# A change to a kernel

A Trainium2 kernel in raw Bass. Each change is traced through the code before it is run; then its result is given, and at the end why.

## The inputs

From the reference program:

~~~python
kernel_name = 'mk_metaformer_d1_conv_nchw256_r4_5e6be4'
~~~

The reference program's inputs, by name, type and shape:

~~~text
x: float32 [8, 64, 16, 16]
L0_conv_w_qkv: float32 [192, 64]
L0_conv_w_dw: float32 [192, 1, 5, 5]
L0_conv_w_pw: float32 [24, 8, 8]
L0_conv_w_proj: float32 [64, 128]
L0_conv_bn_gamma: float32 [64]
L0_conv_bn_beta: float32 [64]
L0_conv_bn_mean: float32 [64]
L0_conv_bn_var: float32 [64]
L0_ffn_Wg: float32 [64, 8]
L0_ffn_bg: float32 [8]
L0_ffn_W1: float32 [8, 64, 256]
L0_ffn_b1: float32 [8, 256]
L0_ffn_W2: float32 [8, 256, 64]
L0_ffn_b2: float32 [8, 64]
~~~

## The kernel

This version passes the check below. Parts that the changes do not touch are left out, as marked.

~~~python
from contextlib import ExitStack
import concourse.bass as bass
from concourse import mybir
import numpy as np
F32 = mybir.dt.float32
F32R = mybir.dt.float32r
ALU = mybir.AluOpType
ACT = mybir.ActivationFunctionType
AX = mybir.AxisListType
B, C, H, W = 8, 64, 16, 16
N = H * W
G, I = 24, 8
QKV = G * I
DY = DX = 5
PAD = DY // 2
HEADS = 16
HD = HEADS * I
HH = HD // 2
KW = HH + 1
NW = HD + HEADS
E, HID, KC = 8, 256, 2
PAIRS = B // 2
PARTS = 2
OF_PART = PAIRS // PARTS
TILES = 4
PT = TILES * 128
LN_C_EPS, LN_T_EPS, BN_EPS, ATT_EPS = 1e-6, 1e-5, 1e-5, 1e-15
C_HEAD = 0
C_PAR = C_HEAD + HEADS
C_IOTA = C_PAR + 2
C_OWN = C_IOTA + E
C_BEFORE = C_OWN + 1
C_END = C_BEFORE + 1
LOW = 64
SPAN = 11
BLOCK = 4
SHIFTS = 8
LATE_SIZE = 4608
# ... lines 39 to 51 left out
def build(nc, x, w_qkv, w_dw, w_pw, w_proj, vectors, wg, w1, b1, w2, b2, consts, select, out):
    ctx = ExitStack()
    with ctx:
        def sb(name, shape, dt=F32):
            return ctx.enter_context(nc.sbuf_tensor(name, shape, dt))
        def sem(name):
            return ctx.enter_context(nc.semaphore(name))
        X = sb("X", [128, 4 * N])
        CEN = sb("CEN", [128, 128])
        IDT = sb("IDT", [128, 128])
        CST = sb("CST", [128, C_END])
        SEL = sb("SEL", [DX * I, SPAN * I])
        WD = sb("WD", [DX * I, G * DY])
        PW = sb("PW", [128, G, I])
        WQ = sb("WQ", [128, QKV])
        WQC = sb("WQC", [128, QKV])
        WARM = sb("WARM", [128, 128])
        WP = sb("WP", [128, C])
        VEC = sb("VEC", [128, 4 * C + E])
        WG = sb("WG", [128, E])
# ... lines 72 to 75 left out
        INV = sb("INV", [128, 2, C])
        BIAS = sb("BIAS", [128, C])
        HALF = sb("HALF", [128, C])
        EULER = sb("EULER", [128, 16])
        EPS1 = sb("EPS1", [128, 1])
        WPS = sb("WPS", [128, 2, C])
        WPM = sb("WPM", [128, 1])
        WGS = sb("WGS", [128, 2, E], F32R)
        WT = sb("WT", [2 * OF_PART * E, PARTS, N])
        W1H, W1L = sb("W1H", [128, E * HID], F32R), sb("W1L", [128, E * HID], F32R)
        PWQ = sb("PWQ", [128, 3, 2, I])
        RS = sb("RS", [128, SHIFTS, 2 * 3 * DY])
        BANDS = sb("BANDS", [128, 3 * 2 * DY, SHIFTS * I])
        SUM = sb("SUM", [128, 64])
        LATE = sb("LATE", [128, LATE_SIZE])
        XP = sb("XP", [128, 4 * N])
        WY = sb("WY", [128, 4, N])
        STATS = sb("STATS", [128, 16, 6])
        VAR1 = sb("VAR1", [128, 4, 16])
        DEV1 = sb("DEV1", [128, 16])
        NWT = sb("NWT", [128, 3, 16])
        R1 = sb("R1", [128, 8, 2])
        MS = sb("MS", [128, 16, 3 * HD])
        MSQ = sb("MSQ", [128, PAIRS, 3, 8, BLOCK, I])
        HEADWISE = sb("HEADWISE", [128, 3 * 2 * 640 + 2 * 4 * 512])
        QP = HEADWISE[:, 0:3840].rearrange("p (q g s j t) -> p q g s j t", q=3, g=2, s=PAIRS, j=5)
        CV = HEADWISE[:, 3840:].rearrange("p (n r t) -> p n r t", n=2, r=4)
        XB = sb("XB", [128, 2, 16, C])
        XBM = sb("XBM", [128, 16])
        SQ2 = sb("SQ2", [128, 2, TILES, C + 1])
        KR = sb("KR", [128, PAIRS, 4, HD])
        VM = sb("VM", [128, PAIRS, 2, 4, 2, KW])
        KV = sb("KV", [128, 2, 2, NW])
        DEN = sb("DEN", [128, 2, TILES, HEADS])
        SM = sb("SM", [128, PAIRS, 2, TILES])
        XS = sb("XS", [128, PAIRS, PT], F32R)
        PLACE = sb("PLACE", [128, 16, E], mybir.dt.uint32)
        GAP = sb("GAP", [128, 5, 16])
        WDN = sb("WDN", [128, 2, PAIRS, 2, E])
        taken = [0]
        def late(*dims):
            first = taken[0]
            taken[0] += int(np.prod(dims))
            assert taken[0] <= LATE_SIZE
            names = " ".join("abcde"[:len(dims)])
            return LATE[:, first:taken[0]].rearrange(f"p ({names}) -> p {names}", **dict(zip("abcde", dims)))
        HRING, IN_MS = 16, 12
        SIZE_H, SIZE_W = (HRING - IN_MS) * PT, 2 * E * N
        hidden_more = HEADWISE[:, 0:SIZE_H].rearrange("p (a b) -> p a b", b=PT)
        WB = HEADWISE[:, SIZE_H:SIZE_H + SIZE_W].rearrange("p (a b c) -> p a b c", a=2, b=E)
        X2 = HEADWISE[:, SIZE_H + SIZE_W:SIZE_H + SIZE_W + 8 * 2 * C].rearrange("p (a b c) -> p a b c", a=8, b=2)
        XC2 = HEADWISE[:, SIZE_H + SIZE_W + 8 * 2 * C:SIZE_H + SIZE_W + 12 * 2 * C].rearrange("p (a b c) -> p a b c", a=2, c=C)
        QT = late(2, 2, N)
        ATT = late(2, TILES, HD)
        ATTT = late(2, PT)
        XHL = late(2, TILES, 2, C)
        LOGITS = late(16, E)
        LARGEST = late(16, E)
        ONEHOT = late(2, 16, E)
        def hidden(n):
            slot = n % HRING
            return MS[:, :, :].rearrange("p j c -> p (j c)")[:, PT * slot:PT * slot + PT] if slot < IN_MS \
                else hidden_more[:, slot - IN_MS, :]
        WH = W1[:, 0:2 * PT].rearrange("p (k t) -> p k t", k=2)
        outs = XP[:, :].rearrange("p (s n) -> p s n", s=PAIRS)
        PAR = CST[:, C_PAR:C_PAR + 2]
        PS = ctx.enter_context(nc.psum_tensor("PS", [128, 8, 512], F32))
        SOFTMAX_PARTS = slice(0, OF_PART * TILES), slice(OF_PART * TILES, PAIRS * TILES)
        STATS_BANKS, WQC_BANK, WARM_BANK = (0, 1, 6, 2), 7, 7
        WARM_UPS, WARM_UPS_BEFORE_QKV, WARM_UPS_BEFORE_CONV, TILE_BANKS = 3, 6, 4, (7, 5)
        RS_BANK = 3
        XT_BANKS = (5, 1)
        QKV_BANKS = (0, 1), (2, 6), (3, 4), (5, 7)
        TURNED_BANKS = (0, 1), (2, 6), (3, 4)
        CONV_BANKS = (5, 7, 0, 1), (6, 2, 3, 4)
        BACK_BANKS, BACK_Q_BANKS = (0, 7, 5, 1), (3, 4)
        CHAIN_BANK = (6, 0, 2, 4)
        H_FEW, H_MANY, FEW = (6, 7), (0, 1, 6, 7), 6
        Y_BANKS, LAST_Y_BANKS = (2, 3, 4), (2, 3, 4, 5, 6, 7, 0, 1)
        TOKEN_BANK = 5
        GATE_BANKS = 1, 4
        QUAD = 4
        WEIGHTED, ADDED_BY_POOL = 6, 4
        x_in, dw_in = [sem("x_in_0"), sem("x_in_1")], sem("dw_in")
        cst_in, sel_in, pw_in, wq_in = sem("cst_in"), sem("sel_in"), sem("pw_in"), sem("wq_in")
        ones_made, ident_made, centre_made = sem("ones_made"), sem("ident_made"), sem("centre_made")
# ... lines 162 to 165 left out
        pwq_made, zeros_set = sem("pwq_made"), sem("zeros_set")
        rs_ready, rs_copied = sem("rs_ready"), sem("rs_copied")
        tokens_up, stats_done = sem("tokens_up"), sem("stats_done")
        wqc_ready, wqc_copied = sem("wqc_ready"), sem("wqc_copied")
        xp_v, xp_s, xp_p = sem("xp_v"), sem("xp_s"), sem("xp_p")
        var_ready, dev1_ready, r1_ready = sem("var_ready"), sem("dev1_ready"), sem("r1_ready")
        qkv_ready, scaled_v, scaled_s = sem("qkv_ready"), sem("scaled_v"), sem("scaled_s")
        heads_turned, qp_v, qp_s = sem("heads_turned"), sem("qp_v"), sem("qp_s")
        band_p, conv_ready, cv_v, cv_s = sem("band_p"), sem("conv_ready"), sem("cv_v"), sem("cv_s")
        back_turned, q_turned, q_first, q_v, q_s = sem("back_turned"), sem("q_turned"), sem("q_first"), sem("q_v"), sem("q_s")
        xt_ready, xb_ready = sem("xt_ready"), sem("xb_ready")
        bn_guarded, inv_ready, wps_ready = sem("bn_guarded"), sem("inv_ready"), sem("wps_ready")
        w_high, w_low = sem("w_high"), sem("w_low")
        ones_set, k_first, v_first = sem("ones_set"), sem("k_first"), sem("v_first")
        second_by_v, second_by_s, sum_made = sem("second_by_v"), sem("second_by_s"), sem("sum_made")
        sq2_wanted, sq2_ready = sem("sq2_wanted"), sem("sq2_ready")
        v2_ready, r2_ready = sem("v2_ready"), sem("r2_ready")
        xh_ready, hi_ready = sem("xh_ready"), sem("hi_ready")
        a_filled, a_read = ([sem(f"a_{k}{s}") for s in range(PAIRS)] for k in ("filled", "read"))
        b_filled, b_read = ([sem(f"b_{k}{s}") for s in range(PAIRS)] for k in ("filled", "read"))
        A_KV, A_NUM, A_ATTT, A_XT = 1, 2, 3, 4
        B_QT, B_NUM, B_PROJ = 1, 2, 3
        gate_ready, gate_read = sem("gate_ready"), sem("gate_read")
        gap_ready, exp_ready, wdn_ready = sem("gap_ready"), sem("exp_ready"), sem("wdn_ready")
# ... lines 190 to 195 left out
        def in_token_order(k, first, last):
            pixels = slice(first, last)
            return (XP[:, 512 * k:512 * k + 512].rearrange("p (r q t) -> p r q t", q=4, r=4)[:, pixels],
                    X[:, 512 * k:512 * k + 512].rearrange("p (t q r) -> p r q t", q=4, r=4)[:, pixels])
        def pixel(j, rows):
            return XP[rows, 128 * j:128 * j + 128]
        def qkv_heads(j, h):
            pair, xr = divmod(j, 4)
            return (MSQ[:, 2 * h + pair, :, :, (xr + 2) % 4, :].rearrange("p q h i -> p h q i"),
                    PS[:, QKV_BANKS[j // 2][h], QKV * (j % 2):QKV * (j % 2) + QKV]
                    .rearrange("p (h q i) -> p h q i", q=3, i=I))
        def first_half(s, q):
            return MSQ[:, s, q].rearrange("p h x i -> p x h i")
        def h_bank(n):
            return H_FEW[n % 2] if n < FEW else H_MANY[(n - FEW) % 4]
        def h_before(n):
            return max((m for m in range(n) if h_bank(m) == h_bank(n)), default=None)
        def second_half(s, kind):
            return PS[:, BACK_BANKS[s], :].rearrange("p (x k c) -> p k x c", k=2, x=4)[:, kind]
        def second_of_q(s):
            half, k = divmod(s, 2)
            return PS[:, BACK_Q_BANKS[k], 256 * half:256 * half + 256].rearrange("p (x c) -> p x c", x=4)
        def head_columns(n, g):
            return PS[:, TURNED_BANKS[n][g], :].rearrange("p (s t) -> p s t", s=PAIRS)
        def blocks(n, g, first):
            return QP[:, 2 - n, g, :, first:first + 4, :].rearrange("p s j t -> p s (j t)")
        def masked_v(s, b):
            return (VM[:, s, 0, :, b, 0:HH].rearrange("p x (h i) -> p x h i", h=8), first_half(s, 2), PAR[:, b:b + 1])
        def y_part(s, e):
            bank, at = (LAST_Y_BANKS[min(e, WEIGHTED)], 0) if s == PAIRS - 1 else (Y_BANKS[(E * s + e) // 2 % 3], N * (e % 2))
            return bank, at, at + N
        def band_factors(q, g):
            return (BANDS[:, DY * (2 * q + g):DY * (2 * q + g) + DY, :]
                    .rearrange("p d (x o) -> p d x o", o=I),
                    RS[:, :, 3 * DY * g + DY * q:3 * DY * g + DY * q + DY].rearrange("p x d -> p d x").unsqueeze(3)
                    .broadcast_to([128, DY, SHIFTS, I]),
                    PWQ[:, q, g, :].unsqueeze(1).unsqueeze(1).broadcast_to([128, DY, SHIFTS, I]))
        spread = nc.dram_tensor("spread_dram", (PAIRS, 2 * E, N), F32, kind="Internal").ap()
        block = ctx.enter_context(nc.Block())
        @block.sync
        def _(sp):
# ... lines 237 to 251 left out
            for h in range(2):
                sp.dma_start(B2[C * h:C * h + C, :], b2).then_inc(b2_in, 16)
            def write_weights(part):
                sp.wait_ge(wt_read, part + 1)
                sp.dma_start(spread[OF_PART * part:OF_PART * (part + 1)].rearrange("s r n -> (s r) n"),
                             WT[:, part, :]).then_inc(wt_out, 16)
                sp.wait_ge(wt_out, 16 * (part + 1))
            def spread_weights(s):
                if s >= 2:
# ... lines 261 to 268 left out
            def spread_over_hidden():
                sp.wait_ge(w_low, 3)
                for k in range(2):
                    sp.dma_start(WH[:, k, :].rearrange("p (b n) -> p b n", b=2),
                                 spread[PAIRS - 1].rearrange("(b e) n -> e b n", b=2)[WEIGHTED + k].unsqueeze(0)
                                 .broadcast_to([128, 2, N])).then_inc(wh_in, 16)
            def store(s):
                sp.wait_ge(out_ready, s + 1)
                sp.dma_start(out[2 * s:2 * s + 2].rearrange("b c y x -> (b c) (y x)"), outs[:, s, :]).then_inc(stored, 16)
# ... lines 278 to 290 left out
        def _(pool):
            pool.memset(WARM[:, :], 0.0).then_inc(warm_set, 1)
            pool.memset(IDT[:, :], 1.0).then_inc(ones_made, 1)
            pool.wait_ge(ones_made, 1)
            pool.affine_select(out=IDT[:, :], in_=IDT[:, :], pattern=[[1, 128]], compare_op=ALU.is_equal, fill=0.0,
                               base=0, channel_multiplier=-1).then_inc(ident_made, 1)
            pool.memset(CEN[:, :], 0.0).then_inc(ones_made, 1)
            pool.wait_ge(ones_made, 2)
# ... lines 299 to 301 left out
            pool.wait_ge(ones_made, 4)
            pool.affine_select(out=CEN[:, :], in_=CEN[:, :], pattern=[[1, 128]], compare_op=ALU.not_equal,
                               fill=1.0 - 1.0 / C, base=0, channel_multiplier=-1).then_inc(centre_made, 1)
            pool.memset(EPS1[:, :], LN_C_EPS).then_inc(pads_set, 1)
            pool.memset(HALF[:, :], -0.5).then_inc(pads_set, 1)
            pool.memset(EULER[:, :], float(np.e)).then_inc(pads_set, 1)
            pool.memset(SQ2[:, :, :, C:C + 1], LN_T_EPS).then_inc(pads_set, 1)
            pool.memset(KV[:, :, :, :], 0.0).then_inc(pads_set, 1)
            pool.wait_ge(pads_set, 5)
            pool.wait_ge(ident_made, 1)
            pool.tensor_tensor(SUM[:, :], IDT[:, 0:64], IDT[:, 64:128], ALU.add).then_inc(sum_made, 1)
            for k in range(2):
                pool.wait_ge(x_in[k], 16)
                pool.tensor_copy(*in_token_order(k, 2 - k, 3 - k)).then_inc(xp_p, 1)
            pool.memset(QP[:, :, :, :, 4, :].rearrange("p q g s t -> p (q g s) t"), 0.0).then_inc(zeros_set, 1)
            pool.wait_ge(cst_in, 16)
            pool.tensor_copy(VM[:, :, :, :, :, HH].rearrange("p s h r b -> p (s h r) b"),
                             PAR.unsqueeze(1).broadcast_to([128, 8 * PAIRS, 2])).then_inc(ones_set, 1)
            pool.wait_ge(pw_in, 16)
            pool.wait_ge(ones_set, 1)
# ... lines 322 to 331 left out
            pool.wait_ge(vec_in, 16)
            pool.tensor_scalar(INV[:, 0, :], VEC[:, 3 * C:4 * C], BN_EPS, None, ALU.add).then_inc(bn_guarded, 1)
            pool.wait_ge(bn_guarded, 1)
            pool.tensor_tensor(INV[:, 1, 0:C // 2], INV[:, 0, 0:C // 2], HALF[:, 0:C // 2], ALU.pow).then_inc(inv_ready, 1)
# ... lines 336 to 338 left out
            for s in range(PAIRS):
                for x in (0, 2):
                    pool.tensor_copy(MS[:, 4 * s + x:4 * s + x + 2, 0:HH].rearrange("p x (h i) -> p x h i", h=8),
                                     first_half(s, 0)[:, 2 - x:4 - x]).then_inc(q_first, 1)
            def deviation(s):
                pool.wait_ge(v2_ready, s + 1)
                pool.tensor_tensor(SM[:, s, 1, :], SM[:, s, 0, :], HALF[:, 0:TILES], ALU.pow).then_inc(r2_ready, 1)
            def exponential(part):
                tiles = SOFTMAX_PARTS[part]
                pool.wait_ge(gap_ready, part + 1)
                pool.tensor_tensor(GAP[:, 1, tiles], EULER[:, tiles], GAP[:, 0, tiles], ALU.pow).then_inc(exp_ready, 1)
            deviation(0)
# ... lines 351 to 357 left out
            for e in range(ADDED_BY_POOL):
                pool.wait_ge(y_read, E * s + e + 1)
                if e >= 1:
                    pool.wait_ge(added, e)
                pool.tensor_tensor(outs[:, s, :], outs[:, s, :], WY[:, e % 4, :], ALU.add).then_inc(added, 1)
        @block.scalar
        def _(act):
# ... lines 365 to 367 left out
            act.wait_ge(x_in[0], 16)
            act.activation(*in_token_order(0, 3, 4), ACT.Copy).then_inc(xp_s, 1)
            act.wait_ge(x_in[1], 16)
            act.activation(*in_token_order(1, 2, 4), ACT.Copy).then_inc(xp_s, 1)
            def scale_qkv(j, h):
                act.wait_ge(qkv_ready, j // 2 + 1)
                to, of = qkv_heads(j, h)
                act.activation(to, of, ACT.Copy, scale=R1[:, j, h:h + 1]).then_inc(scaled_s, 1)
            def copy_rs():
                act.wait_ge(rs_ready, 1)
                act.activation(RS[:, :, :].rearrange("p x d -> p (x d)"), PS[:, RS_BANK, 0:SHIFTS * 2 * 3 * DY], ACT.Copy)\
                    .then_inc(rs_copied, 1)
            act.wait_ge(wqc_ready, 1)
            act.activation(WQC[:, :], PS[:, WQC_BANK, 0:QKV], ACT.Copy).then_inc(wqc_copied, 1)
            copy_rs()
            act.wait_ge(var_ready, 1)
# ... lines 384 to 388 left out
            def place_own(n, g):
                act.wait_ge(heads_turned, 2 * n + g + 1)
                act.activation(blocks(n, g, 0), head_columns(n, g), ACT.Copy, scale=CST[:, C_OWN:C_OWN + 1]).then_inc(qp_s, 1)
            def take_conv(n):
                for r in (2, 3):
                    act.wait_ge(conv_ready, 4 * n + r + 1)
                    act.activation(CV[:, n, r, :], PS[:, CONV_BANKS[n][r], :], ACT.Copy).then_inc(cv_s, 1)
            def split_high():
                act.preload_act_table(ACT.Gelu)
                act.wait_ge(w1_in, 64)
                act.activation(W1H[:, :], W1[:, :], ACT.Copy).then_inc(w_high, 1)
                act.activation(WGS[:, 0, :], WG[:, :], ACT.Copy).then_inc(w_high, 1)
            def first_k(s):
                act.activation(KR[:, s, :, 0:HH].rearrange("p x (h i) -> p x h i", h=8), first_half(s, 1), ACT.Relu)\
                    .then_inc(k_first, 1)
            def second_heads(s):
                act.wait_ge(back_turned, s + 1)
                for b in range(2):
                    act.activation(VM[:, s, 1, :, b, 0:HH], second_half(s, 0), ACT.Copy, scale=PAR[:, b:b + 1])
                act.activation(KR[:, s, :, HH:HD], second_half(s, 1), ACT.Relu).then_inc(second_by_s, 1)
            act.wait_ge(cst_in, 16)
            for n in range(3):
                place_own(n, 0)
                place_own(n, 1)
            act.wait_ge(scaled_v, 8)
            act.wait_ge(scaled_s, 8)
            for s in range(PAIRS):
                first_k(s)
            split_high()
            take_conv(0)
            second_heads(2)
            second_heads(3)
            take_conv(1)
            def relu_qt(s):
                act.wait_ge(b_filled[s], B_QT)
                if s >= 2:
                    act.wait_ge(b_filled[s - 2], B_NUM)
                for b in range(2):
                    i = act.activation(
                        QT[:, s % 2, b, :].rearrange("p (y q r) -> p r q y", q=4, r=4),
                        PS[:, CHAIN_BANK[s] + 1, :].rearrange("p (r q b y) -> p b r q y", r=4, q=4, b=2)[:, b],
                        ACT.Relu)
                i.then_inc(b_read[s], 1)
            def copy_attt(s):
                act.wait_ge(a_filled[s], A_ATTT)
                if s >= 2:
                    act.wait_ge(b_filled[s - 2], B_PROJ)
                act.activation(ATTT[:, s % 2, :], PS[:, CHAIN_BANK[s], :], ACT.Copy).then_inc(a_read[s], 1)
            def square_xc(s):
                act.wait_ge(sq2_wanted, s + 1)
                if s >= 2:
                    act.wait_ge(v2_ready, s - 1)
                act.activation(SQ2[:, s % 2, :, 0:C], XC2[:, s % 2], ACT.Square, scale=C ** -0.5).then_inc(sq2_ready, 1)
            def copy_xs(s):
                act.wait_ge(a_filled[s], A_XT)
                act.activation(XS[:, s, :], PS[:, CHAIN_BANK[s], :], ACT.Copy).then_inc(a_read[s], 1)
            def read_tokens(s):
                act.wait_ge(turned, s + 1)
                if s % OF_PART == 0:
                    act.activation(WT[:, s // OF_PART, :], PS[0:2 * OF_PART * E, TOKEN_BANK, N:2 * N], ACT.Copy)\
                        .then_inc(wt_read, 1)
                act.activation(outs[:, s, :], PS[:, TOKEN_BANK, 0:N], ACT.Copy).then_inc(tokens_read, 1)
            def gelu(s, e):
                for k in range(KC * e, KC * e + KC):
                    n = KC * E * s + k
                    act.wait_ge(h_ready, n + 1)
                    if n >= HRING:
                        act.wait_ge(w2_done, (n - HRING) // KC + 1)
                    act.activation(hidden(n), PS[:, h_bank(n), :], ACT.Gelu, bias=B1[:, k:k + 1]).then_inc(gelu_done, 1)
            act.wait_ge(b1_in, 16)
            def second_q(s):
                act.wait_ge(q_turned, s % 2 + 1)
                act.activation(MS[:, 4 * s:4 * s + 4, HH:HD], second_of_q(s), ACT.Copy).then_inc(q_s, 1)
            second_q(0)
            second_q(2)
            relu_qt(0)
            relu_qt(1)
            copy_attt(0)
            relu_qt(2)
            relu_qt(3)
            square_xc(0)
            copy_attt(1)
            copy_attt(2)
            square_xc(1)
# ... lines 473 to 498 left out
        def _(dve):
            chain = [0]
            def link(i):
                chain[0] += 1
                i.then_inc(v_chain, 1)
                dve.wait_ge(v_chain, chain[0])
            def order_tokens(k):
                dve.wait_ge(x_in[k], 16)
                dve.tensor_copy(*in_token_order(k, 0, 2 - k)).then_inc(xp_v, 1)
            def statistics(k):
                for jp in (2 * k, 2 * k + 1):
                    dve.wait_ge(tokens_up, jp + 1)
                    for n in range(4):
                        i = dve.bn_stats(STATS[:, 4 * jp + n, :], PS[:, STATS_BANKS[jp], C * n:C * n + C])
                i.then_inc(stats_done, 1)
# ... lines 514 to 522 left out
            dve.scalar_tensor_tensor(out=VAR1[:, 3, :], in0=VAR1[:, 1, :], scalar=1.0 / C, in1=VAR1[:, 2, :],
                                     op0=ALU.mult, op1=ALU.add).then_inc(var_ready, 1)
            dve.wait_ge(var_ready, 1)
            dve.wait_ge(dev1_ready, 1)
# ... lines 527 to 531 left out
            dve.scalar_tensor_tensor(out=R1[:, :, :].rearrange("p j h -> p (j h)"), in0=NWT[:, 2, :], scalar=1.5,
                                     in1=NWT[:, 0, :], op0=ALU.add, op1=ALU.mult).then_inc(r1_ready, 1)
            dve.wait_ge(r1_ready, 1)
            def scale_qkv(j):
                dve.wait_ge(qkv_ready, j // 2 + 1)
                to, of = qkv_heads(j, 0)
                dve.tensor_scalar(to, of, R1[:, j, 0:1], None, ALU.mult).then_inc(scaled_v, 1)
            for j in range(8):
                scale_qkv(j)
            def place_before(n, g):
                dve.wait_ge(qp_s, 2 * n + g + 1)
                dve.wait_ge(zeros_set, 1)
                dve.scalar_tensor_tensor(out=blocks(n, g, 1), in0=head_columns(n, g), scalar=CST[:, C_BEFORE:C_BEFORE + 1],
                                         in1=blocks(n, g, 1), op0=ALU.mult, op1=ALU.add).then_inc(qp_v, 1)
            def take_conv(n):
                for r in (0, 1):
                    dve.wait_ge(conv_ready, 4 * n + r + 1)
                    dve.tensor_copy(CV[:, n, r, :], PS[:, CONV_BANKS[n][r], :]).then_inc(cv_v, 1)
            def split_low(part):
                cols = slice(E * HID // 2 * part, E * HID // 2 * (part + 1))
                dve.tensor_tensor(W1L[:, cols], W1[:, cols], W1H[:, cols].bitcast(F32), ALU.subtract).then_inc(w_low, 1)
            def first_v(s):
                for b in range(2):
                    dve.tensor_scalar(*masked_v(s, b), None, ALU.mult).then_inc(v_first, 1)
            def second_heads(s):
                dve.wait_ge(back_turned, s + 1)
                for b in range(2):
                    dve.tensor_scalar(VM[:, s, 1, :, b, 0:HH], second_half(s, 0), PAR[:, b:b + 1], None, ALU.mult)
                dve.tensor_scalar(KR[:, s, :, HH:HD], second_half(s, 1), 0.0, None, ALU.max).then_inc(second_by_v, 1)
            def second_q(s):
                dve.wait_ge(q_turned, s % 2 + 1)
                dve.tensor_copy(MS[:, 4 * s:4 * s + 4, HH:HD], second_of_q(s)).then_inc(q_v, 1)
            def normalisation():
                dve.wait_ge(inv_ready, 2)
                dve.wait_ge(vec_in, 16)
                dve.wait_ge(wp_in, 16)
                link(dve.tensor_tensor(INV[:, 0, :], INV[:, 1, :], VEC[:, 0:C], ALU.mult))
                link(dve.tensor_tensor(BIAS[:, :], VEC[:, 2 * C:3 * C], INV[:, 0, :], ALU.mult))
                link(dve.tensor_tensor(BIAS[:, :], VEC[:, C:2 * C], BIAS[:, :], ALU.subtract))
                link(dve.tensor_tensor(WPS[:, 0, :], WP[:, :], INV[:, 0, :], ALU.mult))
                link(dve.tensor_reduce(WPM[:, :], WPS[:, 0, :], AX.X, ALU.add))
                dve.scalar_tensor_tensor(out=WPS[:, 1, :], in0=WPM[:, :].broadcast_to([128, C]), scalar=-1.0 / C,
                                         in1=WPS[:, 0, :], op0=ALU.mult, op1=ALU.add).then_inc(wps_ready, 1)
            def residual():
                for k in range(2):
                    dve.wait_ge(xt_ready, k + 1)
                    i = dve.tensor_tensor(
                        XB[:, 0, :, :].rearrange("p (h t) c -> p t h c", h=2)[:, 4 * k:4 * k + 4],
                        PS[:, XT_BANKS[k], :].rearrange("p (t h c) -> p t h c", t=4, h=2),
                        BIAS[:, :].unsqueeze(1).unsqueeze(1).broadcast_to([128, 4, 2, C]), ALU.add)
                    i.then_inc(xb_ready, 1)
            def centred_residual():
                dve.wait_ge(xb_ready, 2)
                link(dve.tensor_reduce(XBM[:, :], XB[:, 0, :, :], AX.X, ALU.add))
                link(dve.scalar_tensor_tensor(out=XB[:, 1, :, :], in0=XBM[:, :].unsqueeze(2).broadcast_to([128, 16, C]),
                                              scalar=-1.0 / C, in1=XB[:, 0, :, :], op0=ALU.mult, op1=ALU.add))
# ... lines 588 to 590 left out
                place_before(n, 1)
            dve.wait_ge(scaled_s, 8)
            for s in range(PAIRS):
                first_v(s)
            dve.wait_ge(w_high, 2)
            split_low(0)
            split_low(1)
            dve.tensor_tensor(WGS[:, 1, :], WG[:, :], WGS[:, 0, :].bitcast(F32), ALU.subtract).then_inc(w_low, 1)
            take_conv(0)
            second_heads(0)
            second_heads(1)
            normalisation()
            take_conv(1)
            residual()
            def read_kv(s):
                dve.wait_ge(a_filled[s], A_KV)
                if s >= 2:
                    dve.wait_ge(b_filled[s - 2], B_NUM)
                kv = PS[:, CHAIN_BANK[s], 0:2 * KW].rearrange("p (b v) -> p b v", b=2)
                own = CST[:, C_HEAD:C_HEAD + HEADS].unsqueeze(1)
                for half in range(2):
                    rows, heads = slice(HH * half, HH * half + HH), slice(8 * half, 8 * half + 8)
                    dve.tensor_tensor(KV[rows, s % 2, :, rows].rearrange("p b (h v) -> p b h v", v=I),
                                      kv[rows, :, 0:HH].rearrange("p b (h v) -> p b h v", v=I),
                                      own[rows, :, heads].unsqueeze(3).broadcast_to([HH, 2, 8, I]), ALU.mult)
                dve.tensor_tensor(KV[:, s % 2, :, HD:NW], kv[:, :, HH:KW].broadcast_to([128, 2, HEADS]),
                                  own.broadcast_to([128, 2, HEADS]), ALU.mult).then_inc(a_read[s], 1)
            def attend(s):
                dve.wait_ge(a_filled[s], A_NUM)
                dve.wait_ge(b_filled[s], B_NUM)
                nd = PS[:, CHAIN_BANK[s]:CHAIN_BANK[s] + 2, 0:2 * NW].rearrange("p k (t v) -> p k t v", t=2)
                link(dve.tensor_scalar(DEN[:, 0, :, :].rearrange("p (k t) h -> p k t h", k=2), nd[:, :, :, HD:NW],
                                       ATT_EPS, None, ALU.add))
                link(dve.reciprocal(DEN[:, 1, :, :].rearrange("p t h -> p (t h)"),
                                    DEN[:, 0, :, :].rearrange("p t h -> p (t h)")))
                if s >= 2:
                    dve.wait_ge(a_filled[s - 2], A_ATTT)
                for k, read in enumerate((a_read[s], b_read[s])):
                    dve.tensor_tensor(
                        ATT[:, s % 2, 2 * k:2 * k + 2, :].rearrange("p t (h v) -> p t h v", v=I),
                        nd[:, k, :, 0:HD].rearrange("p t (h v) -> p t h v", v=I),
                        DEN[:, 1, 2 * k:2 * k + 2, :].unsqueeze(3).broadcast_to([128, 2, HEADS, I]), ALU.mult)\
                        .then_inc(read, 1)
            def projected(s):
                return PS[:, CHAIN_BANK[s] + 1, :].rearrange("p (t k c) -> p k t c", t=TILES, k=2)
            def centre(s):
                dve.wait_ge(b_filled[s], B_PROJ)
                if s >= 2:
                    dve.wait_ge(xh_ready, s - 1)
                dve.tensor_tensor(XC2[:, s % 2], projected(s)[:, 1], XB[:, 1, TILES * s:TILES * s + TILES, :], ALU.add)\
                    .then_inc(sq2_wanted, 1)
            def whole(s):
                dve.tensor_tensor(X2[:, 2 * s:2 * s + 2].rearrange("p h b c -> p b h c"),
                                  projected(s)[:, 0].rearrange("p (b h) c -> p b h c", b=2),
                                  XB[:, 0, TILES * s:TILES * s + TILES, :].rearrange("p (b h) c -> p b h c", b=2),
                                  ALU.add).then_inc(b_read[s], 1)
            def variance(s):
                dve.wait_ge(sq2_ready, s + 1)
                dve.tensor_reduce(SM[:, s, 0, :], SQ2[:, s % 2], AX.X, ALU.add).then_inc(v2_ready, 1)
            def scale(s):
                dve.wait_ge(r2_ready, s + 1)
                dve.wait_ge(sq2_wanted, s + 1)
                if s >= 2:
                    dve.wait_ge(a_filled[s - 2], A_XT)
                dve.tensor_tensor(XHL[:, s % 2, :, 0, :].bitcast(F32R), XC2[:, s % 2],
                                  SM[:, s, 1, :].unsqueeze(2).broadcast_to([128, TILES, C]), ALU.mult).then_inc(hi_ready, 1)
            def low(s):
                dve.wait_ge(hi_ready, s + 1)
                for t in range(TILES):
                    i = dve.scalar_tensor_tensor(out=XHL[:, s % 2, t, 1, :].bitcast(F32R), in0=XC2[:, s % 2, t],
                                                 scalar=SM[:, s, 1, t:t + 1], in1=XHL[:, s % 2, t, 0, :],
                                                 op0=ALU.mult, op1=ALU.subtract)
                i.then_inc(xh_ready, 1)
            def read_gates(part):
                tiles = SOFTMAX_PARTS[part]
                count = tiles.stop - tiles.start
                dve.wait_ge(gate_ready, part + 1)
                logits = LOGITS[:, tiles, :]
                of = PS[:, GATE_BANKS[part], 0:2 * E * count].rearrange("p (t k e) -> p k t e", k=2, e=E)
                link(dve.tensor_tensor(logits, of[:, 0], VEC[:, 4 * C:4 * C + E].unsqueeze(1)
                                       .broadcast_to([128, count, E]), ALU.add))
                dve.tensor_tensor(logits, of[:, 1], logits, ALU.add).then_inc(gate_read, 1)
                dve.wait_ge(gate_read, part + 1)
            def gaps(part):
                tiles = SOFTMAX_PARTS[part]
                for t in range(tiles.start, tiles.stop):
                    i = dve.max(LARGEST[:, t, :], LOGITS[:, t, :])
                link(i)
                dve.tensor_tensor(GAP[:, 0, tiles], LARGEST[:, tiles, 1], LARGEST[:, tiles, 0],
                                  ALU.subtract).then_inc(gap_ready, 1)
            def places(part):
                tiles = SOFTMAX_PARTS[part]
                for t in range(tiles.start, tiles.stop):
# ... lines 684 to 689 left out
                link(i)
            def softmax(part):
                tiles, pairs = SOFTMAX_PARTS[part], slice(OF_PART * part, OF_PART * (part + 1))
                O1, O2 = ONEHOT[:, 0, tiles], ONEHOT[:, 1, tiles]
                ex, dn, q1, q2 = (GAP[:, k, tiles] for k in (1, 2, 3, 4))
                def wide(v):
                    return v.unsqueeze(2).broadcast_to([128, tiles.stop - tiles.start, E])
                dve.wait_ge(exp_ready, part + 1)
                link(dve.tensor_scalar(dn, ex, 1.0, None, ALU.add))
                link(dve.reciprocal(q1, dn))
# ... lines 700 to 716 left out
                def weigh(e):
                    bank, at, end = y_part(s, e)
                    dve.scalar_tensor_tensor(out=WY[:, e % 4, :], in0=PS[:, bank, at:end],
                                             scalar=B2[:, e:e + 1], in1=WB[:, s % 2, e, :], op0=ALU.add, op1=ALU.mult)\
                        .then_inc(y_read, 1)
# ... lines 722 to 733 left out
            def weigh_hidden(e):
                dve.wait_ge(wh_in, 32)
                for k in range(KC):
                    n = KC * (E * (PAIRS - 1) + e) + k
                    dve.wait_ge(gelu_done, n + 1)
                    i = dve.tensor_tensor(hidden(n), hidden(n), WH[:, e - WEIGHTED, :], ALU.mult)
                i.then_inc(weighted, 1)
# ... lines 741 to 763 left out
            def finish():
                s = PAIRS - 1
                dve.wait_ge(added, ADDED_BY_POOL)
                for e in range(ADDED_BY_POOL, WEIGHTED):
                    dve.wait_ge(y_read, E * s + e + 1)
                    link(dve.tensor_tensor(outs[:, s, :], outs[:, s, :], WY[:, e % 4, :], ALU.add))
                dve.wait_ge(w2_done, E * PAIRS)
                bank, at, end = y_part(s, WEIGHTED)
                dve.tensor_tensor(outs[:, s, :], PS[:, bank, at:end], outs[:, s, :], ALU.add).then_inc(out_ready, 1)
            second_q(1)
            second_q(3)
            read_kv(0)
            centred_residual()
            read_kv(1)
            attend(0)
            read_kv(2)
            attend(1)
            centre(0)
            whole(0)
            variance(0)
            attend(2)
# ... lines 785 to 824 left out
        def _(pe):
            def mm(bank, cols, lhsT, rhs, start, stop, parts=128):
                return pe.matmul(PS[0:parts, bank, cols[0]:cols[1]], lhsT, rhs, start=start, stop=stop)
            pe.wait_ge(warm_set, 1)
            def warm_up(count, bank):
                for _ in range(count):
                    mm(bank, (0, 128), WARM[:, :], WARM[:, :], True, True)
# ... lines 832 to 852 left out
            def centre_weights():
                pe.wait_ge(centre_made, 1)
                pe.wait_ge(wq_in, 32)
                mm(WQC_BANK, (0, QKV), CEN[:, :], WQ[:, :], True, True).then_inc(wqc_ready, 1)
            def rs():
                pe.wait_ge(sel_in, 16)
# ... lines 859 to 866 left out
            def qkv(jp):
                for j in (2 * jp, 2 * jp + 1):
                    for h in (0, 1) if j % 2 == 0 else (1, 0):
                        rows = slice(C * h, C * h + C)
                        i = mm(QKV_BANKS[jp][h], (QKV * (j % 2), QKV * (j % 2) + QKV),
                               pixel(j, rows), WQC[rows, :], True, True)
                i.then_inc(qkv_ready, 1)
            pe.wait_ge(ident_made, 1)
            turn_tokens(0)
            warm_up(1, WARM_BANK)
# ... lines 877 to 887 left out
            def turn_heads(n, pairs, last):
                for g in range(2):
# ... lines 890 to 892 left out
                    if last:
                        i.then_inc(heads_turned, 1)
            def turn_back():
                pe.wait_ge(cv_v, 2)
                pe.wait_ge(cv_s, 2)
                for s in range(PAIRS):
                    for r in range(4):
                        i = pe.transpose(PS[:, BACK_BANKS[s], :].rearrange("p (x k r o) -> p r k x o", x=4, k=4, r=4)[:, r],
                                         CV[:, 0, r, 128 * s:128 * s + 128], IDT[:, :])
                    i.then_inc(back_turned, 1)
            def turn_back_q():
                pe.wait_ge(cv_v, 4)
                pe.wait_ge(cv_s, 4)
                pe.wait_ge(sum_made, 1)
                for k in range(2):
                    for half in range(2):
                        s = 2 * half + k
                        for r in range(4):
                            i = pe.matmul(PS[:, BACK_Q_BANKS[k], 256 * half:256 * half + 256]
                                          .rearrange("p (x g r o) -> p r g x o", x=4, g=2, r=4)[:, r],
                                          CV[:, 1, r, 128 * s:128 * s + 128], SUM[:, :], start=True, stop=True)
                    i.then_inc(q_turned, 1)
            def turn_input():
                for t in range(8):
                    i = pe.transpose(PS[:, XT_BANKS[t // 4], 128 * (t % 4):128 * (t % 4) + 128],
                                     X[:, 128 * t:128 * t + 128], IDT[:, :])
                    if t % 4 == 3:
                        i.then_inc(xt_ready, 1)
            LINES = (PAD, 0, 1, 3, 4)
            def tap(n, r, c, q, g, after, dy, first, last):
                y0, y1 = max(0, PAD - dy), min(H, H + PAD - dy)
                rows = slice(32 * r, 32 * r + 32)
                at = BLOCK * I * (1 - after)
                return pe.matmul(
                    PS[32 * c:32 * c + 32, CONV_BANKS[n][r], :].rearrange("p (t y) -> p t y", y=H)[:, :, y0:y1],
                    BANDS[rows, DY * (2 * q + g) + dy, at:at + BLOCK * I],
                    QP[rows, q, g, :, after:after + 4, :].rearrange("p s j (b y) -> p s (j b) y", b=2)
                    [:, :, :, y0 + dy - PAD:y1 + dy - PAD], start=first, stop=last)
            def conv_vk():
                taps = [(after, dy) for dy in LINES for after in (0, 1)]
                pe.wait_ge(band_p, 4)
                pe.wait_ge(qp_v, 2)
                for m in (0, 1):
                    for r in range(4):
                        for c in (0, 1):
                            tap(0, r, c, 2, c, *taps[m], m == 0, False)
                pe.wait_ge(qp_v, 4)
                for m in (0, 1):
                    for r in range(4):
                        for c in (2, 3):
                            tap(0, r, c, 1, c - 2, *taps[m], m == 0, False)
                for m in range(2, len(taps)):
                    for r in range(4):
                        for c in range(4):
                            i = tap(0, r, c, 2 - c // 2, c % 2, *taps[m], False, m == len(taps) - 1)
                        if m == len(taps) - 1:
                            i.then_inc(conv_ready, 1)
            def conv_q():
                pe.wait_ge(band_p, 6)
                pe.wait_ge(qp_v, 6)
                for m, dy in enumerate(LINES):
                    if m == 2:
                        turn_back()
                    for r in range(4):
                        for c in range(4):
                            i = tap(1, r, c, 0, c % 2, c // 2, dy, m == 0, m == DY - 1)
                        if m == DY - 1:
                            i.then_inc(conv_ready, 1)
            pe.wait_ge(scaled_v, 4)
            pe.wait_ge(scaled_s, 4)
            turn_heads(0, (0, 2), False)
            turn_heads(1, (0, 2), False)
            pe.wait_ge(scaled_v, 8)
            pe.wait_ge(scaled_s, 8)
            turn_heads(0, (1, 3), True)
            turn_heads(1, (1, 3), True)
            turn_heads(2, range(PAIRS), True)
            warm_up(WARM_UPS_BEFORE_CONV, TILE_BANKS[1])
            conv_vk()
            conv_q()
            pe.wait_ge(second_by_s, 2)
            turn_input()
            def kv(s):
                pe.wait_ge(k_first, PAIRS)
                pe.wait_ge(v_first, 2 * PAIRS)
                pe.wait_ge(ones_set, 1)
                if s < 2:
                    pe.wait_ge(second_by_v, s + 1)
                else:
                    pe.wait_ge(second_by_s, s - 1)
                if s == 0:
                    pe.wait_ge(cv_v, 3)
                for r in range(4):
                    for half in (0, 1) if r % 2 == 0 else (1, 0):
                        rows = slice(HH * half, HH * half + HH)
                        i = pe.matmul(PS[rows, CHAIN_BANK[s], 0:2 * KW], KR[:, s, r, rows],
                                      VM[:, s, half, r].rearrange("p b v -> p (b v)"), start=r == 0, stop=r == 3)
                i.then_inc(a_filled[s], 1)
            def qt(s):
                pe.wait_ge(q_first, 2 * PAIRS)
                pe.wait_ge(q_v if s % 2 else q_s, s // 2 + 1)
                for r in range(4):
                    i = pe.transpose(PS[:, CHAIN_BANK[s] + 1, 128 * r:128 * r + 128], MS[:, 4 * s + r, 0:HD], IDT[:, :])
                i.then_inc(b_filled[s], 1)
            def num(s):
                pe.wait_ge(a_read[s], A_KV)
                pe.wait_ge(b_read[s], B_QT)
                for t in range(TILES):
                    i = mm(CHAIN_BANK[s] + t // 2, (NW * (t % 2), NW * (t % 2) + NW),
                           QT[:, s % 2, t // 2, 128 * (t % 2):128 * (t % 2) + 128], KV[:, s % 2, t // 2, :], True, True)
                    if t == 1:
                        i.then_inc(a_filled[s], 1)
                i.then_inc(b_filled[s], 1)
            def attt(s):
                pe.wait_ge(a_read[s], A_NUM)
                pe.wait_ge(b_read[s], B_NUM)
                for t in range(TILES):
                    i = pe.transpose(PS[:, CHAIN_BANK[s], 128 * t:128 * t + 128], ATT[:, s % 2, t, :], IDT[:, :])
                i.then_inc(a_filled[s], 1)
# ... lines 1012 to 1018 left out
            def xt(s):
                pe.wait_ge(xh_ready, s + 1)
                for t in range(TILES):
                    i = pe.transpose(PS[:, CHAIN_BANK[s], 128 * t:128 * t + 128],
                                     XHL[:, s % 2, t].rearrange("p k c -> p (k c)"), IDT[:, :])
                i.then_inc(a_filled[s], 1)
            def gate(part):
                pairs = range(OF_PART * part, OF_PART * (part + 1))
                for s in pairs:
# ... lines 1028 to 1087 left out
                if s == PAIRS - 1 and e >= WEIGHTED:
                    pe.wait_ge(weighted, e - WEIGHTED + 1)
                    begins, ends = e == WEIGHTED, e == E - 1
                for k, b in ((0, 0), (0, 1), (1, 1), (1, 0)):
                    i = pe.matmul(PS[C * b:C * b + C, bank, at:end],
                                  W2[:, KC * e + k, :], hidden(KC * (E * s + e) + k)[:, N * b:N * b + N],
                                  start=begins and k == 0, stop=ends and k == KC - 1)
                i.then_inc(w2_done, 1)
            kv(0)
            turn_back_q()
            kv(1)
            qt(0)
            pe.wait_ge(xb_ready, 2)
            qt(1)
            num(0)
            kv(2)
            num(1)
            attt(0)
            qt(2)
            qt(3)
            proj(0)
# ... lines 1109 to 1157 left out
def kernel(x, L0_conv_w_qkv, L0_conv_w_dw, L0_conv_w_pw, L0_conv_w_proj, L0_conv_bn_gamma, L0_conv_bn_beta,
# ... lines 1159 to 1161 left out
    def a(v):
        return np.asarray(v)
# ... lines 1164 to 1183 left out
    args = [nc.dram_tensor(k, v.shape, mybir.dt.from_np(v.dtype), kind="ExternalInput").ap() for k, v in arrays.items()]
    args.append(nc.dram_tensor("out_0_dram", (B, C, H, W), F32, kind="ExternalOutput").ap())
# ... lines 1186 to 1189 left out
~~~

## The check

Each version is built for the chip and then run in the instruction-level simulator with its race detector on. The run must end, and the outputs must be finite and agree with the reference within bounds. A version can fail by a data race, a semaphore race, a deadlock, NaN or inf, wrong values, a read of memory that it has not written, or a refusal by the build. The simulator fills memory that was never written with NaN and refuses most reads of bytes that still belong to an earlier tile.

## Change 1, to the kernel above

~~~diff
--- before.py
+++ after.py
@@ -86,7 +86,6 @@
         PWQ = sb("PWQ", [128, 3, 2, I])
         RS = sb("RS", [128, SHIFTS, 2 * 3 * DY])
         BANDS = sb("BANDS", [128, 3 * 2 * DY, SHIFTS * I])
-        SUM = sb("SUM", [128, 64])
         LATE = sb("LATE", [128, LATE_SIZE])
         XP = sb("XP", [128, 4 * N])
         WY = sb("WY", [128, 4, N])
@@ -144,11 +143,11 @@
         STATS_BANKS, WQC_BANK, WARM_BANK = (0, 1, 6, 2), 7, 7
         WARM_UPS, WARM_UPS_BEFORE_QKV, WARM_UPS_BEFORE_CONV, TILE_BANKS = 3, 6, 4, (7, 5)
         RS_BANK = 3
-        XT_BANKS = (5, 1)
+        XT_BANKS = (6, 2)
         QKV_BANKS = (0, 1), (2, 6), (3, 4), (5, 7)
         TURNED_BANKS = (0, 1), (2, 6), (3, 4)
         CONV_BANKS = (5, 7, 0, 1), (6, 2, 3, 4)
-        BACK_BANKS, BACK_Q_BANKS = (0, 7, 5, 1), (3, 4)
+        BACK_BANKS, BACK_Q_BANKS = (0, 1, 5, 7), (3, 4, 5, 2)
         CHAIN_BANK = (6, 0, 2, 4)
         H_FEW, H_MANY, FEW = (6, 7), (0, 1, 6, 7), 6
         Y_BANKS, LAST_Y_BANKS = (2, 3, 4), (2, 3, 4, 5, 6, 7, 0, 1)
@@ -172,12 +171,12 @@
         qkv_ready, scaled_v, scaled_s = sem("qkv_ready"), sem("scaled_v"), sem("scaled_s")
         heads_turned, qp_v, qp_s = sem("heads_turned"), sem("qp_v"), sem("qp_s")
         band_p, conv_ready, cv_v, cv_s = sem("band_p"), sem("conv_ready"), sem("cv_v"), sem("cv_s")
-        back_turned, q_turned, q_first, q_v, q_s = sem("back_turned"), sem("q_turned"), sem("q_first"), sem("q_v"), sem("q_s")
+        back_turned, q_turned, q_first, q_placed, q_added = sem("back_turned"), sem("q_turned"), sem("q_first"), sem("q_placed"), sem("q_added")
         xt_ready, xb_ready = sem("xt_ready"), sem("xb_ready")
         bn_guarded, inv_ready, wps_ready = sem("bn_guarded"), sem("inv_ready"), sem("wps_ready")
         w_high, w_low = sem("w_high"), sem("w_low")
         ones_set, k_first, v_first = sem("ones_set"), sem("k_first"), sem("v_first")
-        second_by_v, second_by_s, sum_made = sem("second_by_v"), sem("second_by_s"), sem("sum_made")
+        second_by_v, second_by_s = sem("second_by_v"), sem("second_by_s")
         sq2_wanted, sq2_ready = sem("sq2_wanted"), sem("sq2_ready")
         v2_ready, r2_ready = sem("v2_ready"), sem("r2_ready")
         xh_ready, hi_ready = sem("xh_ready"), sem("hi_ready")
@@ -212,9 +211,9 @@
             return max((m for m in range(n) if h_bank(m) == h_bank(n)), default=None)
         def second_half(s, kind):
             return PS[:, BACK_BANKS[s], :].rearrange("p (x k c) -> p k x c", k=2, x=4)[:, kind]
-        def second_of_q(s):
-            half, k = divmod(s, 2)
-            return PS[:, BACK_Q_BANKS[k], 256 * half:256 * half + 256].rearrange("p (x c) -> p x c", x=4)
+        def second_of_q(s, part):
+            return (MS[:, 4 * s:4 * s + 4, HH:HD],
+                    PS[:, BACK_Q_BANKS[s], :].rearrange("p (x k c) -> p k x c", k=2, x=4)[:, part])
         def head_columns(n, g):
             return PS[:, TURNED_BANKS[n][g], :].rearrange("p (s t) -> p s t", s=PAIRS)
         def blocks(n, g, first):
@@ -308,8 +307,6 @@
             pool.memset(SQ2[:, :, :, C:C + 1], LN_T_EPS).then_inc(pads_set, 1)
             pool.memset(KV[:, :, :, :], 0.0).then_inc(pads_set, 1)
             pool.wait_ge(pads_set, 5)
-            pool.wait_ge(ident_made, 1)
-            pool.tensor_tensor(SUM[:, :], IDT[:, 0:64], IDT[:, 64:128], ALU.add).then_inc(sum_made, 1)
             for k in range(2):
                 pool.wait_ge(x_in[k], 16)
                 pool.tensor_copy(*in_token_order(k, 2 - k, 3 - k)).then_inc(xp_p, 1)
@@ -416,9 +413,18 @@
                 first_k(s)
             split_high()
             take_conv(0)
+            take_conv(1)
             second_heads(2)
             second_heads(3)
-            take_conv(1)
+            def place_q(s):
+                act.wait_ge(q_turned, s + 1)
+                to, of = second_of_q(s, 0)
+                act.activation(to, of, ACT.Copy).then_inc(q_placed, 1)
+            place_q(0)
+            place_q(1)
+            second_heads(1)
+            place_q(2)
+            place_q(3)
             def relu_qt(s):
                 act.wait_ge(b_filled[s], B_QT)
                 if s >= 2:
@@ -456,11 +462,6 @@
                         act.wait_ge(w2_done, (n - HRING) // KC + 1)
                     act.activation(hidden(n), PS[:, h_bank(n), :], ACT.Gelu, bias=B1[:, k:k + 1]).then_inc(gelu_done, 1)
             act.wait_ge(b1_in, 16)
-            def second_q(s):
-                act.wait_ge(q_turned, s % 2 + 1)
-                act.activation(MS[:, 4 * s:4 * s + 4, HH:HD], second_of_q(s), ACT.Copy).then_inc(q_s, 1)
-            second_q(0)
-            second_q(2)
             relu_qt(0)
             relu_qt(1)
             copy_attt(0)
@@ -559,8 +560,9 @@
                     dve.tensor_scalar(VM[:, s, 1, :, b, 0:HH], second_half(s, 0), PAR[:, b:b + 1], None, ALU.mult)
                 dve.tensor_scalar(KR[:, s, :, HH:HD], second_half(s, 1), 0.0, None, ALU.max).then_inc(second_by_v, 1)
             def second_q(s):
-                dve.wait_ge(q_turned, s % 2 + 1)
-                dve.tensor_copy(MS[:, 4 * s:4 * s + 4, HH:HD], second_of_q(s)).then_inc(q_v, 1)
+                dve.wait_ge(q_placed, s + 1)
+                to, of = second_of_q(s, 1)
+                dve.tensor_tensor(to, of, to, ALU.add).then_inc(q_added, 1)
             def normalisation():
                 dve.wait_ge(inv_ready, 2)
                 dve.wait_ge(vec_in, 16)
@@ -597,10 +599,9 @@
             split_low(1)
             dve.tensor_tensor(WGS[:, 1, :], WG[:, :], WGS[:, 0, :].bitcast(F32), ALU.subtract).then_inc(w_low, 1)
             take_conv(0)
-            second_heads(0)
-            second_heads(1)
             normalisation()
             take_conv(1)
+            second_heads(0)
             residual()
             def read_kv(s):
                 dve.wait_ge(a_filled[s], A_KV)
@@ -770,9 +771,11 @@
                 dve.wait_ge(w2_done, E * PAIRS)
                 bank, at, end = y_part(s, WEIGHTED)
                 dve.tensor_tensor(outs[:, s, :], PS[:, bank, at:end], outs[:, s, :], ALU.add).then_inc(out_ready, 1)
+            second_q(0)
             second_q(1)
+            read_kv(0)
+            second_q(2)
             second_q(3)
-            read_kv(0)
             centred_residual()
             read_kv(1)
             attend(0)
@@ -903,14 +906,14 @@
             def turn_back_q():
                 pe.wait_ge(cv_v, 4)
                 pe.wait_ge(cv_s, 4)
-                pe.wait_ge(sum_made, 1)
-                for k in range(2):
-                    for half in range(2):
-                        s = 2 * half + k
-                        for r in range(4):
-                            i = pe.matmul(PS[:, BACK_Q_BANKS[k], 256 * half:256 * half + 256]
-                                          .rearrange("p (x g r o) -> p r g x o", x=4, g=2, r=4)[:, r],
-                                          CV[:, 1, r, 128 * s:128 * s + 128], SUM[:, :], start=True, stop=True)
+                for s in range(PAIRS):
+                    if s == 2:
+                        pe.wait_ge(second_by_s, 1)
+                    if s == 3:
+                        pe.wait_ge(xb_ready, 2)
+                    for r in range(4):
+                        i = pe.transpose(PS[:, BACK_Q_BANKS[s], :].rearrange("p (x k r o) -> p r k x o", x=4, k=4, r=4)[:, r],
+                                         CV[:, 1, r, 128 * s:128 * s + 128], IDT[:, :])
                     i.then_inc(q_turned, 1)
             def turn_input():
                 for t in range(8):
@@ -951,8 +954,6 @@
                 pe.wait_ge(band_p, 6)
                 pe.wait_ge(qp_v, 6)
                 for m, dy in enumerate(LINES):
-                    if m == 2:
-                        turn_back()
                     for r in range(4):
                         for c in range(4):
                             i = tap(1, r, c, 0, c % 2, c // 2, dy, m == 0, m == DY - 1)
@@ -970,18 +971,20 @@
             warm_up(WARM_UPS_BEFORE_CONV, TILE_BANKS[1])
             conv_vk()
             conv_q()
-            pe.wait_ge(second_by_s, 2)
+            turn_back()
+            pe.wait_ge(cv_v, 4)
             turn_input()
+            turn_back_q()
             def kv(s):
                 pe.wait_ge(k_first, PAIRS)
                 pe.wait_ge(v_first, 2 * PAIRS)
                 pe.wait_ge(ones_set, 1)
-                if s < 2:
-                    pe.wait_ge(second_by_v, s + 1)
+                if s == 0:
+                    pe.wait_ge(second_by_v, 1)
                 else:
-                    pe.wait_ge(second_by_s, s - 1)
-                if s == 0:
-                    pe.wait_ge(cv_v, 3)
+                    pe.wait_ge(second_by_s, (3, 1, 2)[s - 1])
+                if s >= 2:
+                    pe.wait_ge(q_added, PAIRS)
                 for r in range(4):
                     for half in (0, 1) if r % 2 == 0 else (1, 0):
                         rows = slice(HH * half, HH * half + HH)
@@ -990,7 +993,7 @@
                 i.then_inc(a_filled[s], 1)
             def qt(s):
                 pe.wait_ge(q_first, 2 * PAIRS)
-                pe.wait_ge(q_v if s % 2 else q_s, s // 2 + 1)
+                pe.wait_ge(q_added, s + 1)
                 for r in range(4):
                     i = pe.transpose(PS[:, CHAIN_BANK[s] + 1, 128 * r:128 * r + 128], MS[:, 4 * s + r, 0:HD], IDT[:, :])
                 i.then_inc(b_filled[s], 1)
@@ -1094,9 +1097,9 @@
                                   start=begins and k == 0, stop=ends and k == KC - 1)
                 i.then_inc(w2_done, 1)
             kv(0)
-            turn_back_q()
+            pe.wait_ge(second_by_s, 2)
+            qt(0)
             kv(1)
-            qt(0)
             pe.wait_ge(xb_ready, 2)
             qt(1)
             num(0)
~~~

### Trace

1. Hunks in order.
   - `SUM` is removed.
   - `XT_BANKS` becomes (6, 2), `BACK_BANKS` (0, 1, 5, 7), `BACK_Q_BANKS` (3, 4, 5, 2).
   - `q_v`, `q_s` and `sum_made` go; `q_placed` and `q_added` come.
   - `second_of_q(s, part)` now returns a destination in `MS` and one of two halves of a whole bank.
   - Pool loses the `SUM` add and a wait on `ident_made`.
   - ACT runs `take_conv(1)` earlier, gains four `place_q` and `second_heads(1)`, and loses two `second_q`.
   - DVE's `second_q` becomes an add; `second_heads(1)` leaves DVE; `second_heads(0)` moves after `take_conv(1)`.
   - PE's `turn_back_q` becomes transposes. `turn_back`, `turn_input` and `turn_back_q` follow `conv_q`; waits in `kv` and `qt` change; `qt(0)` precedes `kv(1)`.

2. Values: does placing plus adding equal the old matmul with `SUM`? `SUM` was `IDT[:, 0:64] + IDT[:, 64:128]`, so partitions p and p+64 were summed. In `tap(1, r, c, 0, c % 2, c // 2, ...)` partition group c is 2·after + g. The transpose writes `"p (x k r o) -> p r k x o"` with k=4 and o=8, so k is c, and a row of 512 reads as (x, after, g, r, o). `second_of_q` splits it as `"p (x k c)"` with k=2, c=64: k is `after` and c is (g, r, o). The old layout was (x, g, r, o), also 4×64. The target `MS[:, 4*s:4*s+4, HH:HD]` is 4×64. Shapes and sums agree.

3. Is the add legal? `dve.tensor_tensor(to, of, to, ALU.add)` has one PSUM input and one SBUF input, all from partition 0. The PSUM page of the Trainium skill forbids only two tensor inputs from PSUM. The output overlays its own SBUF input element for element, and `tensor_tensor` has no 2-port split. The ACT write goes to SBUF. Legal.

4. `turn_back` waits `cv_v` 2 and `cv_s` 2. Conv 0 used banks 5, 7, 0, 1: DVE copied 5 and 7, ACT copied 0 and 1, each on `conv_ready` 1 to 4. The new `BACK_BANKS` is the same set, all drained. Conv 1 holds 6, 2, 3, 4, so moving the call out of the tap loop meets no open group there.

5. `turn_input` writes 6 and 2. Who read them last? DVE's `take_conv(1)` for r=0, 1, raising `cv_v` to 3 and 4. `pe.wait_ge(cv_v, 4)` stands directly before the call. The DVE count is 2 from conv 0 plus 2 from conv 1 and has no other source, so 4 means both copies ended.

6. `turn_back_q`, trip by trip.
   - s=0, bank 3 and s=1, bank 4: conv 1 rows 2 and 3, read by ACT; `cv_s` 4 covers them.
   - s=2, bank 5: last reader is `second_heads(2)`, the first ACT increment of `second_by_s`, and the wait is for 1.
   - s=3, bank 2: last reader is `residual` with k=1; the wait is `xb_ready` 2.

   Each trip is closed by its own wait. `i.then_inc(q_turned, 1)` sits in the s loop, giving 1 to 4, which `q_turned, s + 1` matches.

7. Can a count on `second_by_s` be met by the wrong increment? ACT issues 2, 3, then 1, so the values 1, 2, 3 mean pairs 2, 3, 1. `(3, 1, 2)[s - 1]` gives kv(1) 3, kv(2) 1, kv(3) 2. kv(0) uses `second_by_v` 1, from DVE's only remaining call. One engine in order feeds each semaphore; the mapping is right.

8. Chain banks against old readers.
   - kv(0), bank 6: `residual` k=0 read it; PE already passed `xb_ready` 2. Dropping `cv_v` 3 is covered by the earlier `cv_v` 4.
   - qt(0), bank 7: `BACK_BANKS[3]`, read by `second_heads(3)`; the added `pe.wait_ge(second_by_s, 2)` covers it.
   - kv(1), bank 0: `second_heads(0)`; `second_by_v` 1 was awaited in kv(0).
   - qt(1), bank 1: `second_heads(1)`; kv(1) awaited `second_by_s` 3.
   - kv(2), bank 2: read by `place_q(3)` and `second_q(3)`; `q_added` 4 is awaited, and the DVE add follows the ACT copy through `q_placed`.
   - qt(2), kv(3), qt(3) on 3, 4, 5: also behind that same `q_added` 4 on PE.

   No bank is rewritten early.

9. ACT and DVE on one bank together? `place_q(s)` reads part 0 and `second_q(s)` reads part 1 only after `q_placed` s+1. `place_q(1)` on bank 4 beside `second_q(0)` on bank 3 is two banks. While ACT runs `second_heads(1)` on bank 1, DVE may read `second_heads(0)` on bank 0 or residual banks 6, 2. No collision.

10. Deadlock.
    - PE in `turn_back_q` at s=3 waits for `residual`, which needs `xt_ready` 2 (already issued), `second_heads(0)` (needs `back_turned` 1) and `normalisation`. `normalisation` needs input DMAs and Pool's `inv_ready`; it already preceded `take_conv(1)` in the passing order, ahead of anything PE changed.
    - ACT reaches `place_q(0)` after `second_heads(3)`; PE's s=0 trip needs only `cv_v` 4 and `cv_s` 4, both earlier in those queues.
    - `place_q(3)` needs `q_turned` 4, which needs `residual`, which precedes all DVE `second_q`.
    - DVE then does `second_q(0)`, `second_q(1)` and `read_kv(0)`, for which kv(0) needs only earlier events.
    - PE's qt(0) needs `q_added` 1; kv(1) needs `second_heads(1)`, behind `place_q(1)`.
    - num(0) needs `relu_qt(0)`, after `place_q(3)`; kv(2) needs `second_q(3)`, which follows `read_kv(0)`.

    The order is acyclic.

11. `MS` bytes: Pool's `q_first` writes 0:HH, the new code HH:HD. qt(s) reads 0:HD after `q_first` 8 and `q_added` s+1, so both writers are awaited.

12. Did the removed `sum_made` wait carry another order? Pool's `KV` memset precedes `pads_set` 5, which Pool awaits before it raises `zeros_set`; DVE waits `zeros_set` in `place_before`, ahead of `read_kv`. `IDT` reaches PE by `ident_made`. `CV` is now read before kv(0), so the later writes of `XC2` and `X2` over `HEADWISE` come behind PE through `a_filled` and `b_filled`. That closes too.

13. `VM` and `KR` of pair 1 are now written by ACT in second-half columns; kv(1) awaits that, `v_first` 8 and `k_first` 4. The values match the old `max` with 0 and the `PAR` product.

14. Lines in `warm_up_tiles`, `proj`, `gate` and others are left out; nothing is assumed about them, and whether an unseen line names a removed semaphore cannot be seen.

15. Weighing: no printed access lacks an ordering wait, the counts match the reordered increments, and the layout sums as before. The riskiest new access is the transpose into bank 2 for s=3 after `residual`, closed by `pe.wait_ge(xb_ready, 2)`; its reuse by kv(2) is closed by `pe.wait_ge(q_added, PAIRS)`. The forecast is a pass.

Verdict before the run: it passes the check (chance of passing: 87 in 100).

### Result

The version passed the check. It also gave the right result on a Trainium2 chip.

## Why change 1 passed

A near version failed with a data race:

~~~text
PsumBankConflict: PSUM bank conflict (core 0): PE WRITE(PS) and the earlier Activation READ(PS) both use PSUM bank 7, partitions 0-31, and nothing orders them: the earlier instruction is Activation instruction #42 and engine PE is only synchronized with Activation instructions through #38.
Prior Instruction I-266 : ACT Activation out=[dt.float32@KR_set+576:[[2048, 128], [128, 4], [1, 64]]] in=[dt.float32@PS_set+3648:[[4096, 128], [128, 4], [1, 64]], 0, 1, 0] func=ActivationFunctionType.Relu  update:S[second_by_s]++1
[cut]
~~~

From that version to this one:

~~~diff
--- before.py
+++ after.py
@@ -148,5 +148,5 @@
         TURNED_BANKS = (0, 1), (2, 6), (3, 4)
         CONV_BANKS = (5, 7, 0, 1), (6, 2, 3, 4)
-        BACK_BANKS, BACK_Q_BANKS = (0, 7, 5, 1), (3, 4, 5, 2)
+        BACK_BANKS, BACK_Q_BANKS = (0, 1, 5, 7), (3, 4, 5, 2)
         CHAIN_BANK = (6, 0, 2, 4)
         H_FEW, H_MANY, FEW = (6, 7), (0, 1, 6, 7), 6
@@ -984,4 +984,6 @@
                 else:
                     pe.wait_ge(second_by_s, (3, 1, 2)[s - 1])
+                if s >= 2:
+                    pe.wait_ge(q_added, PAIRS)
                 for r in range(4):
                     for half in (0, 1) if r % 2 == 0 else (1, 0):
@@ -1096,4 +1098,5 @@
                 i.then_inc(w2_done, 1)
             kv(0)
+            pe.wait_ge(second_by_s, 2)
             qt(0)
             kv(1)
~~~

The place most easily broken is PSUM bank 7. `qt(s)` writes `CHAIN_BANK[s] + 1`, so `qt(0)` writes bank 7, and it stands before `kv(1)`.

In the near version `BACK_BANKS` was (0, 7, 5, 1), which puts pair 1 in bank 7. The message's read starts at `PS_set+3648`, 64 elements into bank 7, and writes `KR_set+576`, which is pair 1, column 64: the Relu of `second_heads(1)`. It raises `second_by_s` for the third time. The PE write is not printed; it is likely `qt(0)`, which had then waited only for `q_first` 8 and `q_added` 1. The latter reaches ACT through `place_q(0)`, four activations before #42, which agrees with "only synchronized with Activation instructions through #38".

This version's (0, 1, 5, 7) gives bank 7 to pair 3, whose `second_heads(3)` makes the second increment, and `pe.wait_ge(second_by_s, 2)` before `qt(0)` awaits that read. Pair 1's bank 1 is first rewritten by `qt(1)`, after `kv(1)` awaited 3.

The deciding rule is in the PSUM page and the message: accesses to one bank and quadrant by two engines need an order. Before the change, `kv(1)` preceded `qt(0)` and waited for `second_by_v` 2, which covered pair 1's read.

The trace in hindsight. The forecast was right. Step 8 decided it: it placed `qt(0)` on bank 7, named `second_heads(3)` as the reader, and closed the pair with `pe.wait_ge(second_by_s, 2)`. Step 7's order of pairs 2, 3, 1 is what makes the value 2 sufficient. Step 15 called bank 2 the riskiest access, whereas the near version broke on bank 7, already closed in step 8. The pass settles step 14's doubt whether a left-out line still names a removed semaphore.

To carry over. When a PSUM drain moves to another engine or a bank write moves earlier on PE, find for each rewritten bank its last reader and that reader's place in its semaphore's count, and check that the writer waits for that value before the write.
